# A change to a kernel

A Trainium2 kernel in raw Bass. Each change is traced through the code before it is run; then its result is given, and at the end why.

## The inputs

From the reference program:

~~~python
kernel_name = 'mk_flamingo_gated_d1_seqx_r4_4e4fe0'
~~~

The reference program's inputs, by name, type and shape:

~~~text
x: float32 [2, 1024, 256]
ctx_768: float32 [2, 64, 192]
g_xattn: float32 [1]
g_ffn: float32 [1]
L0_xattn_g_x: float32 [256]
L0_xattn_b_x: float32 [256]
L0_xattn_g_c: float32 [192]
L0_xattn_b_c: float32 [192]
L0_xattn_Wq: float32 [256, 1024]
L0_xattn_Wk: float32 [192, 1024]
L0_xattn_Wv: float32 [192, 1024]
L0_xattn_Wo: float32 [1024, 256]
L0_ffn_router_w: float32 [256, 8]
L0_ffn_router_b: float32 [8]
L0_ffn_w1: float32 [8, 256, 512]
L0_ffn_b1: float32 [8, 512]
L0_ffn_w2: float32 [8, 512, 256]
L0_ffn_b2: float32 [8, 256]
L0_ffn_sw1: float32 [2, 256, 512]
L0_ffn_sb1: float32 [2, 512]
L0_ffn_sw2: float32 [2, 512, 256]
L0_ffn_sb2: float32 [2, 256]
~~~

## The kernel

This version passes the check below. Parts that the changes do not touch are left out, as marked.

~~~python
import numpy as np
import concourse.bass as bass
from concourse import mybir
from contextlib import ExitStack
F32 = mybir.dt.float32
F32R = mybir.dt.float32r
I32 = mybir.dt.int32
U32 = mybir.dt.uint32
ALU = mybir.AluOpType
ACT = mybir.ActivationFunctionType
AX = mybir.AxisListType
P = 128
BATCH, SEQ, D = 2, 1024, 256
# ... lines 14 to 16 left out
KD = D // P
# ... lines 18 to 23 left out
SHC = S * HC
# ... lines 25 to 27 left out
SUB = 256
TPS = SUB // P
NSUB = TOK // SUB
EARLY = 6
PAIRS = SHC // 2
# ... lines 33 to 45 left out
COPIES = 3
GAP = 32
def build(nc, x, ctx, g_xattn, g_ffn, g_x, b_x, g_c, b_c, Wq, Wk, Wv, Wo,
          router_w, router_b, w1, b1, w2, b2, sw1, sb1, sw2, sb2, out):
    st = ExitStack()
    with st:
# ... lines 52 to 56 left out
        bank = [psum[:, i * BANK:(i + 1) * BANK] for i in range(8)]
        y_rows = nc.dram_tensor("y_rows", [TOK, D], F32, kind="Internal").ap()
        names = nc.dram_tensor("names", [NAME_TILES * P, NAME], F32, kind="Internal").ap()
        y_tok = nc.dram_tensor("y_tok", [TOPK * TOK + NAME_TILES * P, D], F32, kind="Internal").ap()
        HT_WORDS, W_WORDS, SW_WORDS = SHC * SUB, E * HC * D, S * KD * HID
        AT_X = 0
        AT_COLS = AT_X + NT * D
        AT_Y = AT_COLS + 2 * KD * SUB
        AT_YT = AT_Y + 2 * KC * INNER
        AT_W = AT_YT + KD * TOK
        AT_SW = AT_W + 2 * W_WORDS
        AT_STEP = AT_SW + 4 * SW_WORDS
        AT_W2 = AT_STEP + 2 * SUB * 2 + 2 * HT_WORDS
        END = AT_W2 + W_WORDS
        AT_W2_HI = AT_YT + EARLY * KD * SUB - W_WORDS
# ... lines 72 to 79 left out
        xs_all = at_words("xs_all", [P, NT, D], AT_X)
# ... lines 81 to 85 left out
        VW = split("VW", [P, BATCH, NPAIR, D], AT_W + 2 * A_WORDS, AT_W + 3 * A_WORDS)
        w1_raw = at_words("w1_raw", [P, E, KD, HID], AT_W)
        w1_s = split("w1", [P, E, KD, HID], AT_W + W_WORDS, AT_W)
        w2_raw = at_words("w2_raw", [P, E, HC, D], AT_W2)
        w2_s = split("w2", [P, E, HC, D], AT_W2_HI, AT_W2)
# ... lines 91 to 93 left out
        sw2_s = [v[:, SW_WORDS:].rearrange("p (m n) -> p m n", m=SHC) for v in sw_s]
# ... lines 95 to 97 left out
        wo_sb = at_words("wo_sb", [P, NPAIR, D], AT_YT + KD * INNER)
# ... lines 99 to 109 left out
        (Eb0, Eb1, half_sum, zbuf, xn_raw, xn_hi, xn_lo, pt_hi, pt_lo, ybuf, yTb, vbd), scratch = row_of(AT_STEP, [
            ("Eb0", [P, H, CTX], F32), ("Eb1", [P, H, CTX], F32), ("half_sum", [P, H, CTX // 2], F32),
            ("zbuf", [P, 2, D], F32), ("xn_raw", [P, 2, KD, P], F32), ("xn_hi", [P, 2, KD, P], F32R),
            ("xn_lo", [P, 2, KD, P], F32R), ("pt_hi", [P, NPAIR, P], F32R), ("pt_lo", [P, NPAIR, P], F32R),
            ("ybuf", [P, 2, D], F32), ("yTb", [P, 2, KD, P], F32), ("vbd", [P, NPAIR, BATCH, P], F32)])
# ... lines 115 to 117 left out
        (vec_rows, cvec_rows, b2_rows, st1, ones, before, iota_e_i, iota_tile_i, iota_slot_i,
         iota_e, iota_tile, iota_slot, oh, chosen, run_a0, run_a1, run_b0, run_b1, run_e0, run_e1, full_tile, tiles_e,  tot, place, picked, pos_f, passed,
         emap_f, first_row, unused, moved, moved_f, val, idx, prob, dif, ex, den, mv1, ve1, ra, rq, rb, r1, mx, sm, rinv, lg, v8, i8), end = row_of(scratch, [
             ("vec_rows", [NVEC, P], F32), ("cvec_rows", [NCVEC, CK], F32),
             ("b2_rows", [COPIES * GAP, D], F32),
# ... lines 123 to 142 left out
        def shared_buffers(name, cols_at, stage_at):
            return (split(name + "_cols", [P, TPS, KD, P], cols_at, cols_at + KD * SUB),
                    at_words(name + "_stage", [P, 2, 2, SUB], stage_at),
                    split(name + "_hT", [P, SHC, SUB], stage_at + 4 * SUB, stage_at + 4 * SUB + HT_WORDS))
        early = shared_buffers("early", AT_COLS, AT_STEP)
        SUB_WORDS = 2 * KD * SUB + 4 * SUB + 2 * HT_WORDS
        late = shared_buffers("late", AT_W + W_WORDS, AT_W + W_WORDS + 2 * KD * SUB)
        final = shared_buffers("final", AT_W + W_WORDS + SUB_WORDS, AT_W2)
        y_got = [at_words(f"y_got{i}", [P, NT, D], AT_W + i * NT * D) for i in range(2)]
        assert 2 * NT * D <= W_WORDS and SUB_WORDS + 2 * KD * SUB <= W_WORDS
        assert 4 * SUB + 2 * HT_WORDS <= W_WORDS
        (hs, hr, xsl, xsT_hi, xsT_lo, ysl, hr_hi, hr_lo), end = row_of(AT_STEP, [
            ("hs", [P, HID], F32), ("hr", [P, HC, P], F32), ("xsl", [P, 2, D], F32),
            ("xsT_hi", [P, KD, P], F32R), ("xsT_lo", [P, KD, P], F32R), ("ysl", [P, 2, D], F32),
            ("hr_hi", [P, 2, HC, P], F32R), ("hr_lo", [P, 2, HC, P], F32R)])
        PAIR_WORDS = 2 * SUB
        assert 2 * D == PAIR_WORDS and 2 * KD * P == PAIR_WORDS and HID + HC * P == 4 * SUB
# ... lines 160 to 169 left out
        bias_rows = sb("bias_rows", [COPIES * GAP, D], F32R)
# ... lines 171 to 183 left out
        comb_cur = sb("comb_cur", [P, 2, TPS, COPIES * GAP])
        bias_w = sb("bias_w", [COPIES * GAP, 2, SUB], F32R)
# ... lines 186 to 220 left out
        first_pair_used = sem("first_pair_used")
        cols_hi, cols_ready, comb_ready, ct_psum, bias_hi, cur_ready, sh_psum, sh_raw, sh_hi, sh_lo, acc_psum, acc_free = (
            sem(n) for n in ("cols_hi", "cols_ready", "comb_ready", "ct_psum", "bias_hi", "cur_ready", "sh_psum", "sh_raw",
                             "sh_hi", "sh_lo", "acc_psum", "acc_free"))
# ... lines 225 to 243 left out
        def peeled(t):
            return isinstance(t, int)
        STEPS = range(-LEAD, NT + 3)
        LOOP0, LOOP1 = LEAD, NT - LEAD
        TOGETHER = 4
        WQ_BANK, K_BANKS, VEC_BANK = 1, (5, 6), 7
        WQ_DVE, WQ_ACT = (0, 1), (2, 3)
        WARM, WARM_MORE = 16, 10
        FOLD_BANK, FOLDS = 1, 8
        FOLD_HALVES = (range(0, FOLDS // 2), range(FOLDS // 2, FOLDS))
        V_BANKS = (6, 7)
        VW_BANKS = (4, 5, 0, 1, 6, 7, 2, 3)
        VW_AHEAD, VW_FIRST = 2, 4
        VW_ORDER = ((0, 0), (0, 2), (1, 0), (1, 2), (0, 4), (0, 6), (1, 4), (1, 6))
        def attention(eng, step, before={}):
            for i in range(STEPS.start, LOOP0):
                if i in before:
                    before[i]()
                step(i, i % 2, lambda t: 0 <= t < NT, i)
            with eng.Fori(0, (LOOP1 - LOOP0) // TOGETHER) as j:
                for u in range(TOGETHER):
                    step(LOOP0 + u + j * TOGETHER, u % 2, lambda t: True, None)
            for i in range(LOOP1, STEPS.stop):
                if i in before:
                    before[i]()
                step(i, i % 2, lambda t: 0 <= t < NT, i)
        SW_PIECES = LOOP1 - LOOP0
        SW_PIECE = 2 * SW_WORDS // SW_PIECES
        SPLIT = 2
# ... lines 273 to 279 stand in the diff
        DELAY = 3
        HALVES = (range(0, PAIRS // 2), range(PAIRS // 2, PAIRS))
        FIRST_PAIRS = (range(0, 1), range(1, 3), range(3, PAIRS))
        def turn_of(c):
            return c - len(LATER)
        ROUTED0 = 5
        ROUTED1 = SLOT_TILES - 2
        UNROLL = 8
        assert (ROUTED1 - ROUTED0) % UNROLL == 0 and UNROLL % IN_FLIGHT == 0
        def experts(eng):
            regs = [eng.alloc_register(f"expert{n}") for n in range(IN_FLIGHT)]
            def fetch(s, u):
                eng.load(regs[u % IN_FLIGHT], emap[0:1, at(s)])
            return (lambda u: eng.snap(regs[u % IN_FLIGHT], min_val=0, max_val=E - 1)), fetch
        def routed(eng, step, before={}):
            for s in range(ROUTED0):
                if s in before:
                    before[s]()
                step(s, s % 2, s)
            with eng.Fori(0, (ROUTED1 - ROUTED0) // UNROLL) as j:
                for u in range(UNROLL):
                    step(j * UNROLL + (u + ROUTED0), (u + ROUTED0) % 2, u + ROUTED0)
            for s in range(ROUTED1, SLOT_TILES):
                step(s, s % 2, s)
        LAST = NSUB - 1
        assert LAST == EARLY + 1
        ACC, LAST_ACC = 6, 2
        GROUPS_OUT = (3, 0, 1, 2)
        assert EARLY * TPS == 3 * GROUP_OUT
        def group(g):
            return slice(g * GROUP_OUT, (g + 1) * GROUP_OUT)
        def tiles_before(s, par):
            return (s // 2) * 16 if peeled(s) else (s - par) * 8
        @block.sync
        def _(sp):
# ... lines 315 to 368 left out
            def store_late(c):
                for t in range(c * TPS, (c + 1) * TPS):
                    sp.wait_ge(out_ready, t - EARLY * TPS + 1)
                    sp.dma_start(out_rows[:, t, :], xs_all[:, t, :]).then_inc(out_stored, 16)
            for n, g in enumerate(GROUPS_OUT[1:]):
                sp.wait_ge(summed, n + 2)
                sp.dma_start(out_rows[:, group(g), :], xs_all[:, group(g), :]).then_inc(out_stored, 16)
                if n == 0:
                    store_late(EARLY)
            store_late(LAST)
            sp.wait_ge(out_stored, 16 * (len(GROUPS_OUT) - 1 + NT - EARLY * TPS))
        @block.gpsimd
        def _(pool):
# ... lines 382 to 434 left out
            def step(i, par, has, fixed):
# ... lines 436 to 476 left out
            cols_h, cols_l = early[0]
            def columns_rest(c):
                pool.wait_ge(cols_hi, c + 1)
                nc.gpsimd.tensor_tensor(cols_l[:, :, :, :], yT[:, c * TPS:(c + 1) * TPS, :, :],
# ... lines 481 to 491 left out
            attention(pool, step, {-2: lambda: twice(1), NT - 3: beside_last, NT: lambda: name(0, NAMED_FIRST)})
            for n in range(NAMED_FIRST, len(turns), NAMED_PACE):
                pool.wait_ge(sh_hi, 2 + (n - NAMED_FIRST) // NAMED_PACE)
# ... lines 495 to 508 left out
            pool.wait_ge(sh_lo, (EARLY - 1) * PAIRS + 1)
            pool.wait_ge(first_pair_used, 1)
# ... lines 511 to 520 left out
        def _(act):
# ... lines 522 to 534 left out
            for k in range(KC):
                nc.scalar.activation(cnT[0:CK, k, :], bank[0][0:CK, k * P:(k + 1) * P], ACT.Identity,
                                     bias=bc_col[:, k:k + 1], scale=gc_col[:, k:k + 1]).then_inc(cnt_ready, 1)
# ... lines 538 to 577 left out
            def step(i, par, has, fixed):
# ... lines 579 to 595 left out
                if has(i + 3):
# ... lines 597 to 599 left out
                    for k in range(KD):
                        last = nc.scalar.activation(xn_raw[:, q, k, :], bank[0][:, k * P:(k + 1) * P], ACT.Identity,
                                                    bias=bx_col[:, k:k + 1], scale=gx_col[:, k:k + 1])
# ... lines 603 to 611 left out
                if fixed == NT - 1:
                    shared(0, early, range(0, 1))
                if has(i - 1):
# ... lines 615 to 617 left out
                    src = bank[7][:, 0:D].rearrange("p (k n) -> p k n", k=KD)
# ... lines 619 to 625 left out
            def columns(c, buffers):
                nc.scalar.activation(buffers[0][0][:, :, :, :], yT[:, bass.ds(c * TPS, TPS), :, :], ACT.Copy
# ... lines 628 to 633 left out
            def w2_copy(e):
                if e == W2_SPLIT[0]:
                    act.wait_ge(ld_w2, 16)
                if W2_FREE[e]:
                    act.wait_ge(cols_ready, W2_FREE[e])
                nc.scalar.activation(w2_s[0][:, e, :, :], w2_raw[:, e, :, :], ACT.Copy).then_inc(w2_hi_ready, 1)
            def shared(c, buffers, pairs=range(PAIRS), copies=(), ahead=None):
                _, stage, (hT_h, _) = buffers
                for j in pairs:
                    act.wait_ge(sh_psum, c * PAIRS + (j + 1))
                    if j == PAIRS - 1 and ahead:
                        ahead()
                    if not (peeled(c) and (c in (0, LAST) and j < 2)):
                        act.wait_ge(sh_lo, c * PAIRS + (j - 1))
                    for u in range(2):
                        last = nc.scalar.activation(stage[:, j % 2, u, :], bank[2 + j][:, u * SUB:(u + 1) * SUB], ACT.Gelu,
                                                    bias=sb1_col[:, 2 * j + u:2 * j + u + 1])
                    last.then_inc(sh_raw, 1)
                    act.wait_ge(sh_raw, c * PAIRS + (j + 1))
                    nc.scalar.activation(hT_h[:, 2 * j:2 * j + 2, :], stage[:, j % 2, :, :], ACT.Copy).then_inc(sh_hi, 1)
                    for copy in copies[2:] if j == PAIRS - 1 else copies[j:j + 1] if j < 2 else ():
                        copy()
            def fold_all_out():
                fold_out(0)
                fold_out(1)
            def warm_gelu():
                nc.scalar.activation(warm[:, :], minus_half[:, 0:1], ACT.Gelu)
            def exponent(n):
                act.wait_ge(dif_ready, n + 1)
                nc.scalar.activation(ex[:, RANKED[n]], dif[:, RANKED[n]], ACT.Exp).then_inc(ex_ready, 1)
            def exponent_and_columns():
                exponent(0)
                first_columns()
            def first_columns():
                act.wait_ge(yt_ready, TPS)
                act.wait_ge(names_filled, 16)
                columns(0, early)
            attention(act, step, {-3: fold_all_out, -2: values_blocks,
                                  NT - 3: exponent_and_columns, NT - 1: warm_gelu,
                                  NT: lambda: shared(0, early, range(1, 2)),
                                  NT + 1: lambda: shared(0, early, range(2, PAIRS))})
            act.wait_ge(yt_ready, NT)
            columns(1, early)
            exponent(1)
            warm_gelu()
            def copies(c):
                return ([lambda e=e: w1_copy(e) for e in W1_HI.get(c, ())]
                        + [lambda e=e: w2_copy(e) for e in W2_HI.get(c, ())])
# ... lines 682 to 688 stand in the diff
                                     ).then_inc(xt_hi, 1)
            def output(s, par):
                act.wait_ge(ye_psum, s + 1)
                if not peeled(s) or s >= 2:
                    act.wait_ge(y_stored[par], tiles_before(s, par))
                nc.scalar.activation(ysl[:, par, :], bank[6 + par][:, 0:D], ACT.Identity,
                                     scale=table[:, at(s), 2:3].rearrange("p a c -> p (a c)")).then_inc(ye_ready, 1)
            def step(s, par, u):
                if not peeled(s) or s + 1 < SLOT_TILES:
                    turned(s + 1, 1 - par)
                else:
                    act.wait_ge(h_psum, SLOT_TILES)
                    columns(EARLY, late)
                if not peeled(s) or s >= 2:
                    output(s - 2, par)
                act.wait_ge(ht_psum, s + 1)
                act.wait_ge(b1_ready, s + 1)
                if not peeled(s) or s >= 1:
                    act.wait_ge(ht_lo, s)
                for m in range(HC):
                    last = nc.scalar.activation(hr[:, m, :], bank[4 + par][:, m * P:(m + 1) * P], ACT.Gelu,
                                                bias=b1_cur[:, par, m:m + 1])
                last.then_inc(ht_raw, 1)
                act.wait_ge(ht_raw, s + 1)
# ... lines 713 to 718 stand in the diff
            output(SLOT_TILES - 1, (SLOT_TILES - 1) % 2)
            shared(EARLY, late)
            shared(LAST, final)
        @block.tensor
        def _(pe):
            pe.wait_ge(consts, 2)
            def warm(times):
                for n in range(times):
                    nc.tensor.transpose(bank[VEC_BANK][:, 0:P], ident[:, :], ident[:, :])
            warm(WARM)
            def context():
                pe.wait_ge(ld_cvec, 32)
                nc.tensor.transpose(bank[0][0:CK, 2 * P:2 * P + NCVEC], cvec_rows[:, :], ident[0:NCVEC, 0:NCVEC]
                                    ).then_inc(cvec_psum, 1)
                pe.wait_ge(cn_ready, 1)
                for k in range(KC):
                    last = nc.tensor.transpose(bank[0][0:CK, k * P:(k + 1) * P], cn[:, k * CK:(k + 1) * CK], ident[:, :])
                last.then_inc(cnt_psum, 1)
            def heads(w, g, out):
                for u in range(4):
                    c = g * 4 + u
                    for k in range(KC):
                        last = nc.tensor.matmul(out[:, u * P:(u + 1) * P], w[0:CK, k, c * P:(c + 1) * P],
                                                cnT[0:CK, k, :], start=(k == 0), stop=(k == KC - 1))
                last.then_inc(kv_psum, 1)
            context()
            warm(WARM_MORE)
# ... lines 746 to 781 left out
            def values():
                pe.wait_ge(ld_o, 16)
                for n, (b, c0) in enumerate(VW_ORDER):
# ... lines 785 to 792 left out
                    for u in range(2):
                        last = nc.tensor.matmul(bank[VW_BANKS[n]][:, u * D:(u + 1) * D],
# ... lines 795 to 798 left out
            def step(i, par, has, fixed):
# ... lines 800 to 858 left out
                def output(parts, start, stop):
                    b = i // TPB
                    n = 0
                    for p_part, v_part in parts:
                        for c in range(NPAIR):
                            last = nc.tensor.matmul(bank[1][:, 0:D], p_part[:, c, :],
# ... lines 865 to 882 left out
                    output(((pt_lo, VW[0]),), False, True).then_inc(o_psum, 1)
            def hidden(c, buffers, pairs=range(PAIRS)):
                (cols_h, cols_l), _, _ = buffers
                pe.wait_ge(cols_ready, c + 1)
                for j in pairs:
                    if not peeled(c) or c >= 1:
                        pe.wait_ge(sh_raw, (c - 1) * PAIRS + (j + 1))
                    for u in range(2):
                        s, hc = (2 * j + u) // HC, (2 * j + u) % HC
                        n = 0
                        for w_part, x_part in ((sw1_s[0], cols_h), (sw1_s[1], cols_h), (sw1_s[0], cols_l)):
                            for k in range(KD):
                                last = nc.tensor.matmul(bank[2 + j][:, u * SUB:(u + 1) * SUB],
                                                        w_part[:, s, k, hc * P:(hc + 1) * P], x_part[:, :, k, :],
                                                        start=(n == 0), stop=(n == 3 * KD - 1))
                                n += 1
                    last.then_inc(sh_psum, 1)
            def bias_columns(c, steps=1):
                pe.wait_ge(comb_ready, turn_of(c) + 1)
                for n in range(steps):
                    for t in range(TPS):
                        last = nc.tensor.transpose(bank[0][0:COPIES * GAP, n * SUB + t * P:n * SUB + (t + 1) * P],
                                                   comb_cur[:, n, t, :], ident[:, :])
                last.then_inc(ct_psum, 1)
            def later_biases(c):
                pe.wait_ge(cur_ready, turn_of(c) + 1)
                for t in range(TPS):
# ... lines 910 to 916 stand in the diff
                        for m in (2 * j, 2 * j + 1):
                            for w_part in w_parts:
                                last = nc.tensor.matmul(bank[acc + t][:, 0:D], h_part[:, m, t * P:(t + 1) * P],
                                                        w_part[:, m, :],
                                                        start=start and m == 2 * j and w_part is w_parts[0],
                                                        stop=stop and m == 2 * j + 1)
# ... lines 923 to 948 stand in the diff
                fold(0)
                fold(1)
            COUNTS = RANK_TILES * E
            def count_choices(n, ahead, totals):
                pe.wait_ge(chosen_ready, n + 1)
                group = chosen[:, RANKED[n], :].rearrange("p t e -> p (t e)")
                nc.tensor.matmul(ahead, before[:, :], group, start=True, stop=True)
                nc.tensor.matmul(totals, ones[:, :], group, start=True, stop=True).then_inc(count_psum, 1)
            def first_counts():
                pe.wait_ge(sub_ready, NT - 1)
                count_choices(0, bank[2][:, 0:COUNTS], bank[2][:, COUNTS:2 * COUNTS])
            def hidden_first(n):
                pe.wait_ge(rank_read, 1)
                pe.wait_ge(sw_ready, SW_PIECES)
                hidden(0, early, FIRST_PAIRS[n])
            attention(pe, step, {-3: fold_all, -2: value_heads, -1: values,
                                 LOOP1 + 2: first_counts,
                                 **{NT - 1 + n: lambda n=n: hidden_first(n) for n in range(len(FIRST_PAIRS))}})
            project(0, early, with_bias=False)
# ... lines 968 to 978 stand in the diff
                shared_step(c, early, with_later=True)
            def turn(s, par):
                pe.wait_ge(xsl_loaded[par], tiles_before(s, par) + 16)
                if not peeled(s) or s >= 2:
                    pe.wait_ge(xt_lo, s - 1)
                for k in range(KD):
                    last = nc.tensor.transpose(bank[par][:, k * P:(k + 1) * P], xsl[:, par, k * P:(k + 1) * P], ident[:, :])
                last.then_inc(xt_psum, 1)
            def give(s, par, u):
                pe.wait_ge(ht_lo, s + 1)
                if not peeled(s) or s >= 2:
                    pe.wait_ge(ye_ready, s - 1)
                n, e = 0, expert(u)
                for h_part, w_part in ((hr_hi, w2_s[0]), (hr_hi, w2_s[1]), (hr_lo, w2_s[0])):
                    for m in range(HC):
                        last = nc.tensor.matmul(bank[6 + par][:, 0:D], h_part[:, par, m, :],
                                                w_part[:, at(e), m, :].rearrange("p e n -> p (e n)"),
# ... lines 996 to 1001 stand in the diff
                    pe.wait_ge(h_ready, s - 1)
                n, e = 0, expert(u)
                for x_part, w_part in ((xsT_hi, w1_s[0]), (xsT_hi, w1_s[1]), (xsT_lo, w1_s[0])):
                    for k in range(KD):
                        last = nc.tensor.matmul(bank[2 + par][:, :], x_part[:, k, :],
                                                w_part[:, at(e), k, :].rearrange("p e n -> p (e n)"),
                                                start=(n == 0), stop=(n == 3 * KD - 1))
                        n += 1
                last.then_inc(h_psum, 1)
                if not peeled(s) or s + 1 < SLOT_TILES:
                    fetch(s + 1, u + 1)
                    turn(s + 1, 1 - par)
                if not peeled(s) or s >= 2:
                    if peeled(s) and s == 2:
# ... lines 1016 to 1021 stand in the diff
                for m in range(HC):
                    last = nc.tensor.transpose(bank[4 + par][:, m * P:(m + 1) * P], hs[:, m * P:(m + 1) * P], ident[:, :])
# ... lines 1024 to 1030 stand in the diff
            give(SLOT_TILES - 2, SLOT_TILES % 2, SLOT_TILES - 2)
            hidden(EARLY, late, range(0, 1))
            give(SLOT_TILES - 1, (SLOT_TILES - 1) % 2, SLOT_TILES - 1)
            hidden(EARLY, late, range(1, PAIRS))
            bias_columns(EARLY, 2)
            hidden(LAST, final)
            pe.wait_ge(ye_ready, SLOT_TILES)
            project(EARLY, late)
            pe.wait_ge(sh_raw, LAST * PAIRS + TPS)
            project(LAST, final, acc=LAST_ACC, bias=(EARLY, 1))
        @block.vector
        def _(dve):
            dve.sem_inc(acc_free, 2)
            nc.vector.memset(b2_rows[:, :], 0.0).then_inc(rows_zeroed, 1)
            dve.wait_ge(ld_ctx, 16)
            nc.vector.bn_stats(stc[:, :], ctx_sb[:, :]).then_inc(cst_ready, 1)
            dve.wait_ge(cst_ready, 1)
            nc.vector.bn_aggr(mvc[:, :], stc[:, :]).then_inc(cmv_ready, 1)
            dve.wait_ge(crc_ready, 1)
            nc.vector.tensor_scalar(cn[:, :], ctx_sb[:, :], mvc[:, 0:1], rc[:, 0:1], ALU.subtract, ALU.mult
                                    ).then_inc(cn_ready, 1)
            TABLES = 10
            def rank_tables():
                for r in (*run_t[0], *run_t[1], *run_e):
                    nc.vector.memset(r[:, :, :] if len(r.shape) == 3 else r[:, :], 0.0).then_inc(tables_ready, 1)
                dve.wait_ge(counters, 4)
                nc.vector.tensor_copy(iota_e[:, :], iota_e_i[:, :]).then_inc(tables_ready, 1)
                nc.vector.tensor_copy(iota_tile[:, :], iota_tile_i[:, :]).then_inc(tables_ready, 1)
# ... lines 1059 to 1096 left out
            def small_things():
                dve.wait_ge(ld_b2, (2 + 2 * COPIES) * 16)
                nc.vector.tensor_copy(bias_rows[:, :], b2_rows[:, :]).then_inc(b2_hi, 1)
                dve.wait_ge(b2_hi, 1)
                r = slice(2 * GAP, 3 * GAP)
                nc.vector.tensor_tensor(bias_rows[r, :], b2_rows[r, :], bias_rows[r, :].bitcast(F32), ALU.subtract
# ... lines 1103 to 1106 left out
            def step(i, par, has, fixed):
                q = 1 - par
                if has(i - 1):
                    dve.wait_ge(o_psum, i)
                    row = xs_all[:, at(i - 1), :].rearrange("p a d -> p (a d)")
                    nc.vector.scalar_tensor_tensor(row, bank[1][:, 0:D], tg[:, 0:1], row, ALU.mult, ALU.add
# ... lines 1113 to 1190 left out
            def columns_rest(c, buffers):
                cols_h, cols_l = buffers[0]
                dve.wait_ge(cols_hi, c + 1)
                nc.vector.tensor_tensor(cols_l[:, :, :, :], yT[:, bass.ds(c * TPS, TPS), :, :],
                                        cols_h[:, :, :, :].bitcast(F32), ALU.subtract).then_inc(cols_ready, 1)
            def hidden_rest(c, j, buffers):
                _, stage, (hT_h, hT_l) = buffers
                dve.wait_ge(sh_hi, c * PAIRS + (j + 1))
                pair = slice(2 * j, 2 * j + 2)
                nc.vector.tensor_tensor(hT_l[:, pair, :], stage[:, j % 2, :, :], hT_h[:, pair, :].bitcast(F32),
                                        ALU.subtract).then_inc(sh_lo, 1)
# ... lines 1202 to 1254 left out
            def last_places():
                position(0, 1)
                hidden_rest(0, 0, early)
            attention(dve, step, {-2: fold_and_statistics,
                                  LOOP0 - 2: small_things, LOOP1: lambda: choose(0),
                                  NT - 1: first_places, NT: last_places, NT + 1: lambda: hidden_rest(0, 1, early)})
            def bias_weights(*subs):
                for n, b in enumerate(subs):
                    last = nc.vector.tensor_copy(
                        comb_cur[:, n, :, :].rearrange("p t (n e) -> p t n e", n=COPIES)[:, :, :, 0:BIAS_ROWS],
                        comb[:, bass.ds(b * TPS, TPS), :].unsqueeze(2).broadcast_to([P, TPS, COPIES, BIAS_ROWS]))
                last.then_inc(comb_ready, 1)
            def bias_split(c, steps=1):
                dve.wait_ge(ct_psum, turn_of(c) + 1)
                src = bank[0][:, 0:steps * SUB].rearrange("p (n t) -> p n t", n=steps)
                nc.vector.tensor_copy(bias_w[:, 0:steps, :], src[0:COPIES * GAP]).then_inc(bias_hi, 1)
                dve.wait_ge(bias_hi, turn_of(c) + 1)
                part = bias_w[GAP:2 * GAP, 0:steps, :]
                nc.vector.tensor_tensor(part, src[GAP:2 * GAP], part.bitcast(F32), ALU.subtract).then_inc(cur_ready, 1)
            def add_shared(c, t, done):
                dve.wait_ge(acc_psum, c * TPS + (t + 1))
                row = xs_all[:, at(c * TPS + t), :].rearrange("p a d -> p (a d)")
                nc.vector.scalar_tensor_tensor(row, bank[6 + t][:, 0:D], half_tg[:, 0:1], row, ALU.mult, ALU.add
                                               ).then_inc(done, 1)
            def add_later(c):
                dve.wait_ge(bias_psum, c - DELAY + 1)
                for t in range(TPS):
                    row = xs_all[:, at((c - DELAY) * TPS + t), :].rearrange("p a d -> p (a d)")
                    nc.vector.scalar_tensor_tensor(row, bank[1][:, t * D:(t + 1) * D], half_tg[:, 0:1], row, ALU.mult,
                                                   ALU.add)
            hidden_rest(0, 2, early)
            hidden_rest(0, 3, early)
            columns_rest(1, early)
            choose(1)
            weigh(1)
            dve.wait_ge(htg_ready, 1)
            for t in range(TPS):
                add_shared(0, t, acc_free)
            read_counts(1, bank[0][:, 0:COUNTS], bank[1][:, 0:COUNTS])
            rank(1)
            position(1, 0)
            hidden_rest(1, 0, early)
            position(1, 1)
            upto = run_t[1][1][:, PADT:, :]
            link(nc.vector.tensor_tensor(full_tile[:, :, :], upto[:, RANK_TILES - 1, :].unsqueeze(2).broadcast_to([P, E, NT]),
                                         iota_tile[:, :].unsqueeze(1).broadcast_to([P, E, NT]), ALU.is_gt))
            link(nc.vector.tensor_reduce(tiles_e[:, :], full_tile[:, :, :], AX.X, ALU.add))
            link(nc.vector.tensor_copy(run_e[0][:, PADE:], tiles_e[:, :]))
            f, d = 0, 1
            while d < E:
                link(nc.vector.tensor_tensor(run_e[1 - f][:, PADE:], run_e[f][:, PADE:], run_e[f][:, PADE - d:PADE + E - d],
                                             ALU.add))
                f, d = 1 - f, 2 * d
            ends = run_e[f][:, PADE:]
            hidden_rest(1, 1, early)
            for k in range(TOPK):
                link(nc.vector.tensor_tensor(ohp[:, k, :, :], oh[:, k, :, :],
                                             prob[:, k, :].unsqueeze(2).broadcast_to([P, NT, E]), ALU.mult))
# ... lines 1313 to 1318 stand in the diff
                                         ends[:, 0:E - 1].unsqueeze(1).broadcast_to([P, SLOT_TILES, E - 1]), ALU.is_ge))
            link(nc.vector.tensor_reduce(emap_f[:, :], passed[:, :, :], AX.X, ALU.add))
            link(nc.vector.tensor_copy(emap[:, :], emap_f[:, :]))
            hidden_rest(1, 3, early)
            link(nc.vector.tensor_scalar(unused[:, :], tiles_e[:, :], -1.0, float(NT), ALU.mult, ALU.add))
            link(nc.vector.tensor_tensor(moved[:, :, :], passed[:, :, :],
                                         unused[:, 0:E - 1].unsqueeze(1).broadcast_to([P, SLOT_TILES, E - 1]), ALU.mult))
            link(nc.vector.tensor_reduce(moved_f[:, :], moved[:, :, :], AX.X, ALU.add))
            link(nc.vector.tensor_tensor(moved_f[:, :], moved_f[:, :], iota_slot[:, :], ALU.add))
            nc.vector.tensor_copy(name_tile[:, :], moved_f[:, :]).then_inc(routed_all, 1)
            dve.wait_ge(routed_all, 1)
            for t in range(TPS):
                add_shared(1, t, acc_free)
            def w2_rest(e):
                dve.wait_ge(w2_hi_ready, W2_SPLIT.index(e) + 1)
                nc.vector.tensor_tensor(w2_s[1][:, e, :, :], w2_raw[:, e, :, :], w2_s[0][:, e, :, :].bitcast(F32),
                                        ALU.subtract).then_inc(w2_ready, 1)
            def w1_rest(e):
                dve.wait_ge(w1_hi_ready, e + 1)
                nc.vector.tensor_tensor(w1_s[1][:, e, :, :], w1_raw[:, e, :, :], w1_s[0][:, e, :, :].bitcast(F32),
                                        ALU.subtract).then_inc(w1_ready, 1)
# ... lines 1340 to 1351 stand in the diff
                return ([lambda e=e: w1_rest(e) for e in W1_LO.get(c, ())]
                        + [lambda e=e: w2_rest(e) for e in W2_LO.get(c, ())])
# ... lines 1354 to 1360 stand in the diff
                add_step(c - 1)
                hidden_rests(c, early, with_later=True, rests=rests(c), ahead=c + 1)
# ... lines 1363 to 1369 stand in the diff
                                        xsT_hi[:, :, :].bitcast(F32), ALU.subtract).then_inc(xt_lo, 1)
            def hidden_left(s, par):
                dve.wait_ge(ht_hi, s + 1)
                nc.vector.tensor_tensor(hr_lo[:, par, :, :], hr[:, :, :], hr_hi[:, par, :, :].bitcast(F32), ALU.subtract
                                        ).then_inc(ht_lo, 1)
            def step(s, par, u):
                if not peeled(s) or s >= 2:
                    dve.wait_ge(ht_raw, s - 1)
                nc.vector.tensor_copy(b1_cur[:, par, :], b1_col[:, bass.ds(expert(u) * HC, HC)]).then_inc(b1_ready, 1)
                dve.wait_ge(h_psum, s + 1)
                nc.vector.tensor_copy(hs[:, :], bank[2 + par][:, :]).then_inc(h_ready, 1)
                if not peeled(s) or s + 1 < SLOT_TILES:
                    fetch(s + 1, u + 1)
                    turned(s + 1, 1 - par)
                if not peeled(s) or s >= 1:
# ... lines 1385 to 1396 stand in the diff
                dve.wait_ge(got[g], 16 * TOPK)
                nc.vector.tensor_tensor(y_got[0][:, group(g), :], y_got[0][:, group(g), :], y_got[1][:, group(g), :],
                                        ALU.add).then_inc(pair_summed, 1)
                dve.wait_ge(pair_summed, n + 1)
                nc.vector.tensor_tensor(xs_all[:, group(g), :], xs_all[:, group(g), :], y_got[0][:, group(g), :],
                                        ALU.add).then_inc(summed, 1)
            def add_last(c, acc):
                for t in range(TPS):
                    dve.wait_ge(acc_psum, c * TPS + (t + 1))
                    nc.vector.scalar_tensor_tensor(xs_all[:, c * TPS + t, :], bank[acc + t][:, 0:D], half_tg[:, 0:1],
# ... lines 1407 to 1413 stand in the diff
            add_got(2)
            add_got(3)
            add_last(LAST, LAST_ACC)
_INS = ['x', 'ctx_768', 'g_xattn', 'g_ffn', 'L0_xattn_g_x', 'L0_xattn_b_x', 'L0_xattn_g_c', 'L0_xattn_b_c', 'L0_xattn_Wq',
        'L0_xattn_Wk', 'L0_xattn_Wv', 'L0_xattn_Wo', 'L0_ffn_router_w', 'L0_ffn_router_b', 'L0_ffn_w1', 'L0_ffn_b1',
        'L0_ffn_w2', 'L0_ffn_b2', 'L0_ffn_sw1', 'L0_ffn_sb1', 'L0_ffn_sw2', 'L0_ffn_sb2']
def kernel(**inputs):
    import numpy as _np
    import concourse.bacc as _bacc
    from concourse import mybir as _mybir
    from concourse.bass_utils import run_bass_kernel_spmd as _run
    nc = _bacc.Bacc("TRN2", target_bir_lowering=False, num_devices=1)
    arrays, args = {}, []
    for name in _INS:
        a = _np.ascontiguousarray(inputs[name])
        arrays[f"in_{name}"] = a
        args.append(nc.dram_tensor(f"in_{name}", a.shape, _mybir.dt.from_np(a.dtype), kind="ExternalInput").ap())
    out = nc.dram_tensor("out_0", (BATCH, SEQ, D), F32, kind="ExternalOutput").ap()
    build(nc, *args, out)
    r = _run(nc, [arrays], core_ids=[0])
    return r.results[0]["out_0"]
~~~

## The check

Each version is built for the chip and then run in the instruction-level simulator with its race detector on. The run must end, and the outputs must be finite and agree with the reference within bounds. A version can fail by a data race, a semaphore race, a deadlock, NaN or inf, wrong values, a read of memory that it has not written, or a refusal by the build. The simulator fills memory that was never written with NaN and refuses most reads of bytes that still belong to an earlier tile. The race detector takes semaphore waits and drains, with what follows from them, as order. Queue order serves between TensorE's matmuls and transposes, except in the row-tile case below; on another engine it does not order a compute instruction's write after an earlier compute instruction's read, whatever the distance. It also counts as data races, when nothing orders them, two engines on one PSUM bank and 32-partition quadrant, reads included; two matmuls from different row tiles of one tiling mode into one bank and quadrant; and two Pool instructions in which different Q7 cores both read or both write the same 16 partitions, the cores being counted from each operand's start partition. A wait on an engine's compute instruction covers its earlier compute instructions. Most reads of SBUF or PSUM bytes last written under another tensor's name are refused, padding included.

## Change 1, to the kernel above

~~~diff
--- before.py
+++ after.py
@@ -273,7 +273,7 @@
         W1_HI = {1: (0, 1, 2), 2: (3, 4, 5), 3: (6, 7)}
         W2_HI = {3: (1,), 4: (2, 3, 4, 5), 5: (6, 7)}
         W1_LO = {2: (0, 1, 2), 3: (3, 4, 5), 4: (6, 7)}
-        W2_LO = {4: (1, 2), 5: (3, 4, 5, 6)}
+        W2_LO = {4: (1, 2), 5: (3, 4, 5)}
         W2_SPLIT = (1, 2, 3, 4, 5, 6, 7, 0)
         LATER = (0, 1)
         NAMED_FIRST, NAMED_PACE = 4, 2
@@ -682,7 +682,6 @@
             act.wait_ge(o_psum, NT)
             for c in range(1, EARLY):
                 shared(c, early, copies=copies(c), ahead=(lambda: columns(c + 1, early)) if c + 1 < EARLY else None)
-            w2_copy(0)
             def turned(s, par):
                 act.wait_ge(xt_psum, s + 1)
                 nc.scalar.activation(xsT_hi[:, :, :], bank[par][:, 0:D].rearrange("p (k n) -> p k n", k=KD), ACT.Copy
@@ -713,6 +712,7 @@
                 nc.scalar.activation(hr_hi[:, par, :, :], hr[:, :, :], ACT.Copy).then_inc(ht_hi, 1)
             act.wait_ge(sh_lo, (EARLY - 1) * PAIRS + 2)
             turned(0, 0)
+            w2_copy(0)
             routed(act, step)
             output(SLOT_TILES - 2, SLOT_TILES % 2)
             columns(LAST, final)
@@ -910,7 +910,7 @@
                     last = nc.tensor.matmul(bank[1][:, t * D:(t + 1) * D], bias_w[:, 1, t * P:(t + 1) * P],
                                             bias_rows[:, :], start=True, stop=True)
                 last.then_inc(bias_psum, 1)
-            def project(c, buffers, with_bias=True, with_later=False, middle=None, acc=ACC, bias=None):
+            def projection(buffers, acc):
                 _, _, (hT_h, hT_l) = buffers
                 def products(j, h_part, w_parts, start=False, stop=False):
                     for t in range(TPS):
@@ -923,26 +923,27 @@
                         if stop:
                             last.then_inc(acc_psum, 1)
                     return last
+                def add_bias(turn, slot):
+                    pe.wait_ge(cur_ready, turn_of(turn) + 1)
+                    for t in range(TPS):
+                        nc.tensor.matmul(bank[acc + t][:, 0:D], bias_w[:, slot, t * P:(t + 1) * P], bias_rows[:, :],
+                                         start=False, stop=False)
+                return products, hT_h, hT_l, add_bias
+            def project(c, buffers, with_bias=True, with_later=False, acc=ACC, bias=None):
+                products, hT_h, hT_l, add_bias = projection(buffers, acc)
                 turn, slot = bias or (c, 0)
                 if acc == ACC:
                     pe.wait_ge(acc_free, c * TPS + TPS)
                 for j in range(PAIRS):
                     pe.wait_ge(sh_hi, c * PAIRS + (j + 1))
-                    used = products(j, hT_h, sw2_s, start=(j == 0))
-                    if j == 0 and middle:
-                        used.then_inc(first_pair_used, 1)
+                    products(j, hT_h, sw2_s, start=(j == 0))
                     if j == 1 and with_bias:
-                        pe.wait_ge(cur_ready, turn_of(turn) + 1)
-                        for t in range(TPS):
-                            nc.tensor.matmul(bank[acc + t][:, 0:D], bias_w[:, slot, t * P:(t + 1) * P], bias_rows[:, :],
-                                             start=False, stop=False)
+                        add_bias(turn, slot)
                         if with_later:
                             later_biases(c)
                     if j >= 1:
                         pe.wait_ge(sh_lo, c * PAIRS + j)
                         products(j - 1, hT_l, sw2_s[0:1])
-                if middle:
-                    middle()
                 pe.wait_ge(sh_lo, c * PAIRS + PAIRS)
                 products(PAIRS - 1, hT_l, sw2_s[0:1], stop=True)
             def fold_all():
@@ -968,11 +969,11 @@
             count_choices(1, bank[0][:, 0:COUNTS], bank[1][:, 0:COUNTS])
             hidden(1, early)
             project(1, early, with_bias=False)
-            def shared_step(c, buffers, with_later=False, middle=None):
+            def shared_step(c, buffers, with_later=False):
                 hidden(c, buffers, HALVES[0])
                 bias_columns(c, 2 if with_later else 1)
                 hidden(c, buffers, HALVES[1])
-                project(c, buffers, with_later=with_later, middle=middle)
+                project(c, buffers, with_later=with_later)
             pe.wait_ge(b2_ready, 1)
             shared_step(SPLIT, early)
             with pe.Fori(DELAY, DELAY + len(LATER)) as c:
@@ -996,6 +997,33 @@
                                                 start=(n == 0), stop=(n == 3 * HC - 1))
                         n += 1
                 last.then_inc(ye_psum, 1)
+            last_early = EARLY - 1
+            products, hT_h, hT_l, add_bias = projection(early, ACC)
+            def last_hi(j):
+                pe.wait_ge(sh_hi, last_early * PAIRS + (j + 1))
+                return products(j, hT_h, sw2_s, start=(j == 0))
+            def last_lo(j):
+                pe.wait_ge(sh_lo, last_early * PAIRS + (j + 1))
+                products(j, hT_l, sw2_s[0:1], stop=(j == PAIRS - 1))
+            def last_early_sub():
+                hidden(last_early, early, HALVES[0])
+                bias_columns(last_early)
+                hidden(last_early, early, range(2, 3))
+                pe.wait_ge(acc_free, last_early * TPS + TPS)
+                last_hi(0).then_inc(first_pair_used, 1)
+                hidden(last_early, early, range(3, PAIRS))
+                last_hi(1)
+                add_bias(last_early, 0)
+                last_lo(0)
+                turn(0, 0)
+                last_lo(1)
+                last_hi(2)
+            def left_of_last_early(s):
+                if s == 0:
+                    last_hi(3)
+                if s == 1:
+                    last_lo(2)
+                    last_lo(3)
             def step(s, par, u):
                 pe.wait_ge(xt_lo, s + 1)
                 if not peeled(s) or s >= 2:
@@ -1016,6 +1044,8 @@
                         pe.wait_ge(w2_ready, E)
                         pe.wait_ge(acc_free, EARLY * TPS + 2)
                     give(s - 2, par, u - 2)
+                if peeled(s) and s < 2:
+                    left_of_last_early(s)
                 pe.wait_ge(h_ready, s + 1)
                 if not peeled(s) or s >= 2:
                     pe.wait_ge(ht_raw, s - 1)
@@ -1024,7 +1054,7 @@
                 last.then_inc(ht_psum, 1)
             expert, fetch = experts(pe)
             fetch(0, 0)
-            shared_step(EARLY - 1, early, middle=lambda: turn(0, 0))
+            last_early_sub()
             pe.wait_ge(w1_ready, E)
             pe.wait_ge(sh_raw, EARLY * PAIRS)
             routed(pe, step)
@@ -1313,6 +1343,7 @@
             link(nc.vector.tensor_tensor(place[:, :, :], ohp[:, 0, :, :], ohp[:, 1, :, :], ALU.add))
             link(nc.vector.memset(comb[:, :, :], 1.0))
             link(nc.vector.tensor_scalar(comb[:, :, 0:E], place[:, :, :], float(S), None, ALU.mult))
+            bias_weights(SPLIT)
             hidden_rest(1, 2, early)
             columns_rest(2, early)
             link(nc.vector.tensor_tensor(passed[:, :, :], iota_slot[:, :].unsqueeze(2).broadcast_to([P, SLOT_TILES, E - 1]),
@@ -1340,12 +1371,12 @@
             def hidden_rests(c, buffers, with_later=False, rests=(), ahead=None):
                 for j in range(PAIRS):
                     hidden_rest(c, j, buffers)
-                    if j == 1 and not (peeled(c) and c == LAST):
+                    if j == 0 and not (peeled(c) and c == LAST):
                         bias_split(c, 2 if with_later or (peeled(c) and c == EARLY) else 1)
                     if j == PAIRS - 2 and ahead:
                         columns_rest(ahead, buffers)
-                    if j < len(rests):
-                        rests[j]()
+                    if 1 <= j <= len(rests):
+                        rests[j - 1]()
                 if with_later:
                     add_later(c)
             def rests(c):
@@ -1354,7 +1385,6 @@
             def add_step(c):
                 for t in range(TPS):
                     add_shared(c, t, acc_free)
-            bias_weights(SPLIT)
             hidden_rests(SPLIT, early, rests=rests(SPLIT), ahead=SPLIT + 1)
             for c in range(DELAY, DELAY + len(LATER)):
                 bias_weights(c, c - DELAY)
@@ -1363,7 +1393,6 @@
             bias_weights(EARLY - 1)
             add_step(EARLY - 2)
             hidden_rests(EARLY - 1, early, rests=rests(EARLY - 1))
-            bias_weights(EARLY, LAST)
             def turned(s, par):
                 dve.wait_ge(xt_hi, s + 1)
                 nc.vector.tensor_tensor(xsT_lo[:, :, :], bank[par][:, 0:D].rearrange("p (k n) -> p k n", k=KD),
@@ -1385,12 +1414,15 @@
                     hidden_left(s - 1, 1 - par)
                 if peeled(s) and s + 1 == SLOT_TILES:
                     columns_rest(EARLY, late)
+            def late_start():
+                add_step(EARLY - 1)
+                bias_weights(EARLY, LAST)
             expert, fetch = experts(dve)
             fetch(0, 0)
             turned(0, 0)
+            w2_rest(6)
             w2_rest(7)
-            add_step(EARLY - 1)
-            routed(dve, step, {1: lambda: w2_rest(0)})
+            routed(dve, step, {1: lambda: w2_rest(0), 2: late_start})
             hidden_left(SLOT_TILES - 1, (SLOT_TILES - 1) % 2)
             def add_got(n):
                 g = GROUPS_OUT[n]
@@ -1407,7 +1439,7 @@
                                                    xs_all[:, c * TPS + t, :], ALU.mult, ALU.add).then_inc(out_ready, 1)
             columns_rest(LAST, final)
             hidden_rests(EARLY, late)
-            hidden_rests(LAST, final, rests=[lambda: None, lambda: add_got(0)])
+            hidden_rests(LAST, final, rests=[lambda: add_got(0)])
             dve.wait_ge(summed, 1)
             add_got(1)
             add_last(EARLY, ACC)
~~~

### Trace

1. Hunks in order.
   - W2_LO[5] loses expert 6.
   - ACT: `w2_copy(0)` goes behind `turned(0, 0)`.
   - PE: `project` is split into `projection` and helpers (banks 6/7, `sh_hi`, `sh_lo`, `cur_ready`, `acc_psum`), and `middle` goes.
   - PE: the new `last_early_sub` and `left_of_last_early` push `last_hi(3)`, `last_lo(2)` and `last_lo(3)` into routed steps 0 and 1.
   - DVE: `bias_weights(SPLIT)` goes earlier (`comb_cur`, `comb_ready`).
   - DVE: in `hidden_rests`, `bias_split` moves to j == 0 and `rests` shift by one pair.
   - DVE: `bias_weights(EARLY, LAST)` and `add_step(EARLY - 1)` move to `late_start` before step 2. `w2_rest(6)` is called by hand.

2. Sizes. `W1_HI` names experts 0 to 7 and `W2_SPLIT` has eight entries, so E = 8. The bank indexing `bank[2 + j]` with banks 6/7 for ACC gives PAIRS = 4: SHC = 8, HC = 4, HID = 512. In words from AT_STEP, the early stage is 0–1024, hT_h 1024–3072 and hT_l 3072–5120, with 512 per pair. On the same words: hs 0–512, hr 512–1024, xsl 1024–1536, xsT 1536–2048, ysl 2048–2560, hr_hi 2560–3584, hr_lo 3584–4608.

3. Is a deferred read overwritten? `last_hi(3)` reads 2560–3072, which is hr_hi for par 0. ACT writes it in step 0 after `act.wait_ge(ht_psum, s + 1)`, whose increment follows `left_of_last_early(0)` on PE, so it is covered. `last_lo(2)` reads 4096–4608, hr_lo for par 1. DVE writes that in `hidden_left(1)` after `ht_hi` 2, hence after `ht_psum` 2, which follows `left_of_last_early(1)`. Words 4608–5120 (pair 3 of hT_l) lie under none of the row's tiles. No race here.

4. Does hs overwrite stage slot 0 while `hidden_rest(5, 2)` still reads it? PE no longer waits for all of `sh_lo` before routed. But `pe.wait_ge(xt_lo, s + 1)` at step 0 waits on DVE's `turned(0, 0)`, which is behind every `hidden_rest(5, j)`, and DVE's hs write waits for `h_psum`. Ordered. For xsT_hi, ACT keeps `act.wait_ge(sh_lo, (EARLY - 1) * PAIRS + 2)`, and `xt_psum` follows `last_hi(1)`. For xsl, `last_hi(0).then_inc(first_pair_used, 1)` still frees pair 0, and the gpsimd block keeps its two waits.

5. Is the accumulation in banks 6/7 whole? The order is hi0, hi1, bias, lo0, lo1, hi2, hi3, lo2, lo3. `start` falls only on hi0, `stop` only on lo3, each t has its own bank, and `turn(0, 0)` between them writes bank 0. Under the Trainium skill's PSUM rule, `first_mm` clears only its own bank, so a turn or routed matmul in banks 0 to 5 does not touch this group. The sum is complete.

6. Bank 0: `turn(0, 0)` comes after `add_bias`, whose `cur_ready` wait covers both DVE reads in `bias_split`. Banks 2 to 5 are freed by `pe.wait_ge(sh_raw, EARLY * PAIRS)` before routed. Both close.

7. Can `bias_split` at j == 0 stall? It waits for `ct_psum`, produced after `hidden(c, buffers, HALVES[0])`, which needs `cols_ready` c + 1, `sh_raw` of the previous c, and `comb_ready`. None of these wait on `hidden_rest(c, 1)`. Its overwrite of `bias_w` follows the earlier bias matmuls, because `bias_columns(c)` is behind them on PE. No stall.

8. `bias_weights(SPLIT)` reads `comb` right after `link(...)` wrote it. `link` is left out; it receives an issued instruction, and the following linked operations rely on its result at once. `comb_ready` keeps its order: SPLIT is first and `turn_of(2) + 1` = 1.

9. `late_start`: `add_step(5)` needs `acc_psum` 11 and 12, raised by `last_lo(3)` in PE step 1. DVE reaches it after its step 1, and PE step 2 waits for `acc_free` 14 = 2 + 12. PE's step 1 needs only DVE's steps 0 and 1. No cycle there.

10. Now the rests, by count. The new line is `if 1 <= j <= len(rests):` with `rests[j - 1]()` inside `for j in range(PAIRS)`. With j = 0..3, only indices 0, 1 and 2 can be called: three slots where the old `if j < len(rests)` gave four. Do all lists have at most three?
   - c = 2: W1_LO (0, 1, 2), three, all run.
   - c = 3: W1_LO (3, 4, 5), three, all run.
   - c = 4: W1_LO (6, 7) plus W2_LO (1, 2), four. j = 1 runs `w1_rest(6)`, j = 2 `w1_rest(7)`, j = 3 `w2_rest(1)`. `w2_rest(2)` is index 3 and would need j = 4, which never comes.
   - c = 5: W2_LO (3, 4, 5), three, all run. The list at 5 was cut to fit; the one at 4 was not.
   
   The DVE loop `for c in range(DELAY, DELAY + len(LATER))` is Python, c = 3 and 4, and passes `rests=rests(c)`, so c = 4 really gets this list.

11. Is expert 2 picked up elsewhere? Printed calls by hand are `w2_rest(6)`, `w2_rest(7)` and `w2_rest(0)`. So `w2_rest` runs for 1, 3, 4, 5, 6, 7, 0: seven increments of `w2_ready`. In the old code they were 1, 2, 3, 4, 5, 6, 7, 0: exactly eight = E, which leaves no spare increment from an unseen line.

12. Who waits? In PE step 2: `if peeled(s) and s == 2:` then `pe.wait_ge(w2_ready, E)`, i.e. 8. ROUTED0 = 5, so step 2 is peeled and runs this. The semaphore stops at 7 and PE never issues `give(0)`. `ye_psum` stays 0, ACT stops in `output(0, 0)` of its step 2, DVE runs out of `ht_psum`-driven work soon after, and sync waits for `out_stored` for ever. w1 is unaffected: eight `w1_rest` calls still satisfy `pe.wait_ge(w1_ready, E)`.

13. Does something fail before that? The moved `w2_copy(0)` still comes eighth in `W2_SPLIT`, so `w2_rest(0)`'s wait for `w2_hi_ready` 8 is met. The missing low part of expert 2 would give raw leftovers in `w2_s[1]`, but only after the wait that never passes. The overlays of steps 3 to 6 showed no race. The forecast is a hang on every schedule at PE's `w2_ready` wait, because the shifted `rests` slots drop `w2_rest(2)` at c = 4.

Verdict before the run: it deadlocks (chance of passing: 3 in 100).

### Result

The version deadlocked.

~~~text
DeadlockException: Deadlock detected!
simulate(): machine quiescent with 7 timeline(s) still parked — deadlock:
  The program has branches, so an instruction said to be still to come may never run.
  Core 0: PE is stuck at I-4395 (EventSemaphore, just before kernel.py:995): w2_ready (Sem191) is 7 and must be >= 8. Everything found on this core that adds to it has run; DVE I-6865 (TensorTensor, kernel.py:1365) is the last in program order.
  Core 0: ACT is stuck at I-2075 (Activation, kernel.py:693): ye_psum (Sem240) is 0 and must be >= 1. PE I-4441 (Matmult, kernel.py:995) would add 1, but comes 20 instructions after I-4395, where PE is stuck; 14 more instructions would add to it.
  Core 0: SP is stuck at I-297 (TensorLoad, kernel.py:359): xt_psum (Sem230) is 4 and must be >= 5. PE I-4478 (Matmult, kernel.py:986) would add 1, but comes 40 instructions after I-4395, where PE is stuck; 10 more instructions would add to it.
  Core 0: DVE is stuck at I-6922 (TensorCopy, kernel.py:1409): h_psum (Sem234) is 3 and must be >= 4. PE I-4473 (Matmult, kernel.py:1034) would add 1, but comes 36 instructions after I-4395, where PE is stuck; 11 more instructions would add to it.
  Core 0: PL is stuck at I-1094 (RegisterMove, just before kernel.py:505): ye_ready (Sem241) is 0 and must be >= 1. ACT I-2075 (Activation, kernel.py:693) would add 1, but ACT is stuck at it; 14 more instructions would add to it.
~~~

## Trying a fix

Steps 10 to 12 found it. The missing eighth count of w2_ready (7, must be >= 8, PE I-4395) is w2_rest(2), index 3 of the c = 4 list, which the line "if 1 <= j <= len(rests):" cannot reach; the ACT, SP, DVE and PL lines follow from that wait.

~~~diff
--- before.py
+++ after.py
@@ -1376,6 +1376,7 @@
                     if j == PAIRS - 2 and ahead:
                         columns_rest(ahead, buffers)
-                    if 1 <= j <= len(rests):
-                        rests[j - 1]()
+                    if j >= 1:
+                        for rest in rests[j - 1:] if j == PAIRS - 1 else rests[j - 1:j]:
+                            rest()
                 if with_later:
                     add_later(c)
~~~

At c = 4 the last pair now runs w2_rest(1) and w2_rest(2), which gives eight increments of w2_ready; lists of one or three entries run as before. w2_rest(2) needs w2_hi_ready 2, raised by ACT's copy at pair 0 of c = 4, so no new cycle appears. DVE had already passed late_start in the failing run. The remaining risk is a race or wrong value in the routed steps after give(0), which the hang hid. Chance of passing: 88 in 100.

The patched version passed the check.

The run confirms the cure: `w2_rest(2)` is issued, the eighth count arrives, and no race or wrong value showed after `give(0)` in the simulator; the patched version was not run on a chip. The try's "no new cycle appears" also rests on the values of `W2_FREE`, which can hold back ACT's copy and are left out; the run that passed bears it out. Nothing of the change is given up. Its lists and the `bias_split` at j == 0 stay, and the c = 4 list only shares its last pair between two calls. No other printed list is longer than its slots.

## Why change 1 failed

The deciding rule comes from the code: a wait for at least a count passes only when the increments issued add up to that count. The Trainium skill's page "Debugging Trainium Hangs" lists unsatisfiable semaphore waits as a cause of hangs, so a chip would hang too (not run). Before the change, `if j < len(rests)` with `rests[j]()` gave one slot per pair, which was enough for the longest list.

The trace in hindsight. The forecast of a deadlock was right, and steps 10 to 12 decided it.

Step 12 is false in two side claims. "DVE runs out of `ht_psum`-driven work": DVE is parked on `h_psum`, 3 of 4. "sync waits for `out_stored` for ever": SP is parked earlier, on `xt_psum`, 4 of 5.

Step 8 rested on `link`, which is left out. The failing run got past `late_start`, since DVE was waiting for the fourth `h_psum`, which bears out step 9, and step 7 for the turns before `routed`; `hidden_rests(EARLY, late)` and its `bias_split` come after `routed` and were not reached. The patched version ran those too. It keeps the moved `bias_weights(SPLIT)` and the overlays of steps 3 to 6 and passed the check; that settles nothing about a chip.

To carry over. When a change shifts the loop index at which a list of deferred calls runs, count the slots left against the longest list passed in, then compare the issued increments with the constant that the consumer waits for.
